# Two local-attention and feed-forward stacks around one grouped-query causal attention layer

A Trainium2 kernel in raw Bass, and a series of changes to it. Each change is traced through the code, then its result is given.

The kernel keeps all 2048 tokens transposed in SBUF and runs a stack of six layers, one middle attention layer, and a second stack of six layers. Each compute engine has its own program, with a `Fori` over the layers, an inner `Fori` over the sequences and four head groups per sequence, peeled at both ends so that scores, softmax and output lag the projections by one or two steps. TensorE writes the eight PSUM banks, ScalarE runs the squares, exponentials, logarithms, Gelus and copies, VectorE does the rotary products, softmax maxima and sums, and residuals, and gpsimd adds `sqsum` and `rotated` and scales the probabilities into `band`. Counting semaphores order everything: each producer increments on completion, and each consumer waits for a count worked out from the layer, the sequence and the group.

## The inputs

The reference program's inputs, by name, type and shape:

~~~text
L0_attn_x: float32 [8, 256, 128]
L0_attn_Wq: float32 [128, 128]
L0_attn_bq: float32 [128]
L0_attn_Wk: float32 [128, 32]
L0_attn_bk: float32 [32]
L0_attn_Wv: float32 [128, 32]
L0_attn_bv: float32 [32]
L0_attn_Wo: float32 [128, 128]
L0_attn_bo: float32 [128]
L0_ffn_Wqkv: float32 [6, 128, 3072]
L0_ffn_q_scale: float32 [6, 64]
L0_ffn_k_scale: float32 [6, 64]
L0_ffn_Wo: float32 [6, 1024, 128]
L0_ffn_ln_g: float32 [6, 128]
L0_ffn_ln_b: float32 [6, 128]
L0_ffn_W1: float32 [6, 128, 682]
L0_ffn_b1: float32 [6, 682]
L0_ffn_W2: float32 [6, 341, 128]
L0_ffn_b2: float32 [6, 128]
~~~

## The kernel

This version passes the check below. Parts that the changes do not touch are left out, as marked.

~~~python
from contextlib import ExitStack
import numpy as np
import concourse.bass as bass
from concourse import mybir
F32 = mybir.dt.float32
BF16 = mybir.dt.bfloat16
ALU = mybir.AluOpType
ACT = mybir.ActivationFunctionType
AX_X = mybir.AxisListType.X
P = 128
DIM = 128
DEPTH = 6
HEADS = 16
DIM_HEAD = 64
HALF = DIM_HEAD // 2
WINDOW = 32
INNER = HEADS * DIM_HEAD
DIM_INNER = int(DIM * 4 * 2 / 3)
QK_SCALE = 8.0
M_HEADS = 16
M_GROUPS = 4
M_DIM = DIM // M_HEADS
M_REP = M_HEADS // M_GROUPS
B = 8
T = 256
TOKENS = B * T
GH = P // HALF
GROUPS = HEADS // GH
STEPS = B * GROUPS
KEYS = 2 * WINDOW
BAND = P + WINDOW
KPAD = T + WINDOW
CHUNK = 512
CHUNKS = TOKENS // CHUNK
SEQ_PER_CHUNK = CHUNK // T
FFN_ROWS = [128, 128, DIM_INNER - 256]
FFN_BLOCKS = len(FFN_ROWS)
MASKED = -1.0e30
LN_EPS = 1e-5
INV_NORM_MAX = 1e12
SQ_SCALE = 2.0**16
LN2 = 0.6931471805599453
M_CHUNK_HEADS = 4
M_CHUNKS = M_HEADS // M_CHUNK_HEADS
def rotary_constants():
    f = np.float32
    half = np.arange(0, DIM_HEAD, 2, dtype=f)
    inv_freq = f(1.0) / np.power(f(10000.0), half / f(DIM_HEAD))
    t = np.arange(T, dtype=f)
    angle = (t[:, None] * inv_freq[None, :]).astype(f)
    base = ((half + f(0.4 * DIM_HEAD)) / f(1.4 * DIM_HEAD)).astype(f)
    power = ((t - f(T // 2)) / f(WINDOW // 2)).astype(f)
    scale = np.power(base[None, :], power[:, None]).astype(f)
    cos, sin = np.cos(angle), np.sin(angle)
    cq, sq = cos * scale * f(QK_SCALE), sin * scale * f(QK_SCALE)
    ck, sk = cos * (f(1.0) / scale), sin * (f(1.0) / scale)
    rows = np.stack([cq, sq, -sq, ck, sk, -sk]).transpose(2, 0, 1)
    return np.ascontiguousarray(np.tile(rows, (GH, 1, 1)).astype(f))
def window_mask():
    a = np.arange(P)[:, None, None] % WINDOW
    window = np.arange(2)[None, :, None] * (P // WINDOW) + np.arange(P)[:, None, None] // WINDOW
    k = np.arange(KEYS)[None, None, :]
    seen = (k >= a) & (k <= a + WINDOW) & ((window > 0) | (k >= WINDOW))
    return np.where(seen, 0.0, MASKED).astype(np.float32)
def middle_rotary():
    f = np.float32
    freq = np.exp(-(np.arange(0, M_DIM, 2, dtype=f) / f(M_DIM)) * np.log(f(10000.0))).astype(f)
    angle = (np.arange(T, dtype=f)[:, None] * freq).astype(f)
    d = np.arange(P) % M_DIM
    cos, sin = np.cos(angle)[:, d // 2].T, np.sin(angle)[:, d // 2].T
    return np.ascontiguousarray(np.stack([cos, np.where(d % 2 == 0, -1.0, 1.0)[:, None] * sin], 1).astype(f))
def constants():
    f = np.float32
    own_head = (np.arange(P)[:, None] // M_DIM == np.arange(M_HEADS)[None, :]).astype(f)
    causal = np.where(np.arange(P)[None, :] <= np.arange(P)[:, None], 0.0, MASKED).astype(f)
    block = (np.arange(P)[:, None] // HALF == np.arange(P)[None, :] // HALF).astype(f)
    return {
        "identity": np.eye(P, dtype=f),
        "centre": (np.eye(P) - 1.0 / P).astype(f),
        "average": np.full((P, P), 1.0 / P, f),
        "same_head": block,
        "rotary": rotary_constants().reshape(P, -1),
        "mask": window_mask().reshape(P, -1),
        "m_rotary": middle_rotary().reshape(P, -1),
        "own_head": own_head,
        "causal": causal,
    }
def build_macaron(nc, io):
    out = io["out"]
    values = constants()
    const_dram = {n: nc.inline_tensor(v, name="const_" + n).ap() for n, v in values.items()}
    with ExitStack() as ctx:
        def sb(name, shape, dt=F32):
            return ctx.enter_context(nc.sbuf_tensor(name, shape, dt))
        def sem(name):
            return ctx.enter_context(nc.semaphore(name))
        ps_pair = [ctx.enter_context(nc.psum_tensor(f"ps_pair{i}", [P, 2, 512], F32)) for i in range(4)]
        bank = [ps_pair[i // 2][:, i % 2, :] for i in range(8)]
        cst = {n: sb("c_" + n, list(v.shape)) for n, v in values.items()}
        ident = cst["identity"]
        rot = cst["rotary"][:, :].rearrange("p (r t) -> p r t", r=6)
        ident_bf = sb("ident_bf", [P, P], BF16)
        mask_bf = sb("mask_bf", [P, 2, KEYS], BF16)
        causal_bf = sb("causal_bf", [P, P], BF16)
        eps_col = sb("eps_col", [P, 1])
        rnorm_col = sb("rnorm_col", [P, 1])
        xT = sb("xT", [P, TOKENS + T])
        baseT = sb("baseT", [P, TOKENS])
        shifted = sb("shifted", [P, TOKENS])
        normed = sb("normed", [P, TOKENS])
        wqkv = sb("wqkv", [P, 3 * INNER])
        wo = sb("wo", [P, INNER // P, DIM])
        w1 = sb("w1", [P, 2 * DIM_INNER])
        w2 = sb("w2", [P, FFN_BLOCKS, DIM])
        ffn_cols = sb("ffn_cols", [P, 3 + 2 * FFN_BLOCKS])
        b1 = ffn_cols[:, 3:].rearrange("p (a m) -> p a m", a=2)
        qk_cols = sb("qk_cols", [P, 4])
        xs = sb("xs", [P, T])
        tab_a = sb("tab_a", [P, 2, 2, T])
        tab_b = sb("tab_b", [P, 2, 2, T])
        squares = sb("squares", [P, 2, 2, T])
        sqsum = sb("sqsum", [P, 2, T])
        rot_a = sb("rot_a", [P, 2, 2, T])
        rot_b = sb("rot_b", [P, 2, 2, T])
        rotated = sb("rotated", [P, 2, 2, T])
        rnorm = sb("rnorm", [P, 2, T])
        qfin = sb("qfin", [P, 2, T])
        kblock = sb("kblock", [P, 2, GH, KPAD])
        nmax = sb("nmax", [P, 2 * GH])
        probs = sb("probs", [P, 2 * GH, KEYS])
        psum_row = sb("psum_row", [P, 2 * GH])
        prec = sb("prec", [P, 2 * GH])
        band = sb("band", [P, 2 * GH, BAND])
        bandT = sb("bandT", [P, GH, P + WINDOW + P])
        vals = sb("vals", [P, 4, 2, GH * DIM_HEAD])
        outT = sb("outT", [P, INNER // P, T])
        f_sq = sb("f_sq", [P, 2, CHUNK])
        f_rstd = sb("f_rstd", [P, 2, CHUNK])
        f_gelu = sb("f_gelu", [P, FFN_BLOCKS, CHUNK])
        f_h = sb("f_h", [P, 2, FFN_BLOCKS, CHUNK])
        m_w = sb("m_w", [P, 4, P])
        m_wk = sb("m_wk", [P, 2 * M_GROUPS * M_DIM])
        m_wo = sb("m_wo", [P, DIM])
        m_bo = sb("m_bo", [P, 1])
        m_brow = sb("m_brow", [1, 4, P])
        m_bin = sb("m_bin", [1, P + 2 * M_GROUPS * M_DIM])
        ones_row = sb("ones_row", [1, T])
        m_h = xs
        m_rot = rot_a[:, :, :, :].rearrange("p a b t -> p (a b t)")
        m_rope = sb("m_rope", [P, 2, T])
        m_kz = kblock[:, :, :, :].rearrange("p a b t -> p (a b t)")
        m_kblock = sb("m_kblock", [P, M_HEADS, T])
        m_v = sb("m_v", [P, 2, M_GROUPS * M_DIM])
        m_nmax = sb("m_nmax", [P, M_CHUNK_HEADS])
        m_sum = sb("m_sum", [P, M_CHUNK_HEADS])
        m_rec = sb("m_rec", [P, M_CHUNK_HEADS])
        m_e = rot_b[:, :, :, :].rearrange("p a b t -> p (a b) t")
        m_pT = rotated[:, :, :, :].rearrange("p a b t -> p (a b t)").rearrange("p (k h q) -> p k h q", k=2, h=M_CHUNK_HEADS)
        m_o = sb("m_o", [P, 2, DIM])
        m_oT = sb("m_oT", [P, T])
        s = {n: sem(n) for n in (
# ... lines 162 to 167 left out
            "rotated_parts", "x_updated", "max_ready", "shifted_scores", "sum_ready", "prec_ready", "qk_final",
            "sqsum_ready", "rotated_ready", "band_ready",
            "f_gate", "f_a", "f_gelued", "f_mixed", "f_y", "f_x",
            "m_copied", "m_qk", "m_parts", "m_roped", "m_kblocked", "m_vdone", "m_vsaved",
# ... lines 172 to 176 left out
        def chunks_before(stack, layer):
            return CHUNKS * (stack * (DEPTH + 1) + 1) + layer * CHUNKS
        def ln_tensor(pe, q, base, src, started):
            def centre(c):
                if started is not None:
                    pe.wait_ge(started[0], started[1] + (c + 1 if started[2] else 0))
                if c >= 2:
                    pe.wait_ge(q["scaled"], base + c - 1)
                pe.matmul(bank[c % 2], cst["centre"][:, :], src[:, c * CHUNK:(c + 1) * CHUNK],
                          start=True, stop=True).then_inc(q["centred"], 1)
            def variance(c):
                pe.wait_ge(q["squared"], base + c + 1)
                if c >= 2:
                    pe.wait_ge(q["logged"], base + c - 1)
                pe.matmul(bank[2 + c % 2], cst["average"][:, :], f_sq[:, c % 2, :],
                          start=True, stop=True).then_inc(q["var"], 1)
# ... lines 193 to 197 left out
        def ln_scalar(act, q, base):
            def square(c):
                act.wait_ge(q["centred"], base + c + 1)
                if c >= 2:
                    act.wait_ge(q["var"], base + c - 1)
                act.activation(f_sq[:, c % 2, :], bank[c % 2], ACT.Square).then_inc(q["squared"], 1)
            def rstd(c):
                act.wait_ge(q["var"], base + c + 1)
                if c >= 2:
                    act.wait_ge(q["scaled"], base + c - 1)
                act.activation(f_rstd[:, c % 2, :], bank[2 + c % 2], ACT.Ln, bias=eps_col[:, 0:1]).then_inc(q["logged"], 1)
                act.wait_ge(q["logged"], base + c + 1)
                act.activation(f_rstd[:, c % 2, :], f_rstd[:, c % 2, :], ACT.Exp, scale=-0.5).then_inc(q["rstd"], 1)
            for c in range(CHUNKS + 1):
                if c < CHUNKS:
                    square(c)
                if c >= 1:
                    rstd(c - 1)
# ... lines 216 to 274 left out
        def _(pe):
            def proj_qk(S0, g, peeled):
                if not (peeled and g == 0):
                    pe.wait_ge(s["rotated_parts"], S0 + g)
                for i in range(2):
                    for p in range(2):
                        at = i * INNER + (2 * g + p) * P
                        mm = pe.matmul(bank[i][:, p * T:(p + 1) * T],
                                       wqkv[:, at:at + P], xs[:, :],
                                       start=True, stop=True)
                mm.then_inc(s["qk_ready"], 1)
            def proj_v(S0, g, peeled):
                if not (peeled and g < 3):
                    pe.wait_ge(s["out_saved"], S0 + g - 2)
                elif g >= 1:
                    pe.wait_ge(s["v_saved"], S0 + g)
                w = wqkv[:, 2 * INNER + g * GH * DIM_HEAD:2 * INNER + (g + 1) * GH * DIM_HEAD]
                for hf in range(2):
                    mm = pe.matmul(bank[6][:, hf * 256:(hf + 1) * 256], xs[:, hf * P:(hf + 1) * P], w, start=True, stop=True)
                mm.then_inc(s["v_ready"], 1)
            def scores(S0, g, n):
                pe.wait_ge(s["qk_final"], S0 + g)
                if n is None or n >= 2:
                    pe.wait_ge(s["shifted_scores"], S0 + g - 1)
                pe.matmul(bank[3].rearrange("p (f h k) -> p f h k", f=2, h=GH), ident_bf[:, :],
# ... lines 300 to 310 left out
            def turn_probs(S0, U0, g, n, after_y):
                pe.wait_ge(s["band_ready"], S0 + g - 1)
                if n is None or n >= 3:
                    pe.wait_ge(s["pt_saved"], S0 + g - 2)
                if after_y:
# ... lines 316 to 324 left out
            def norms(S0, g, peeled):
                pe.wait_ge(s["sqsum_ready"], S0 + g + 1)
                if not (peeled and g == 0):
                    pe.wait_ge(s["ss_logged"], S0 + g)
                pe.matmul(bank[2], cst["same_head"][:, :], sqsum[:, :, :].rearrange("p a t -> p (a t)"),
                          start=True, stop=True).then_inc(s["ss_ready"], 1)
# ... lines 331 to 345 left out
            def project_out(S0, g):
                pe.wait_ge(s["out_saved"], S0 + g - 2)
                for c in range(INNER // P):
                    mm = pe.matmul(bank[7][:, T:2 * T], wo[:, c, :], outT[:, c, :], start=(c == 0), stop=(c == INNER // P - 1))
                mm.then_inc(s["y_ready"], 1)
# ... lines 351 to 366 left out
                def down(c, first_x):
                    pe.wait_ge(s["f_mixed"], (C0 + c + 1) * FFN_BLOCKS)
                    if c < 2:
                        pe.wait_ge(q["scaled"], C0 + CHUNKS)
                    else:
                        pe.wait_ge(s["f_x"], first_x + c - 1)
                    for m, rows in enumerate(FFN_ROWS):
                        mm = pe.matmul(bank[c % 2], w2[0:rows, m, :], f_h[0:rows, c % 2, m, :], start=(m == 0), stop=(m == FFN_BLOCKS - 1))
                    mm.then_inc(s["f_y"], 1)
                return up, down
            def layer_body(stack, layer):
                S0 = stack * DEPTH * STEPS + layer * STEPS
                U0 = stack * DEPTH * (B + 1) + layer * (B + 1)
                Y0 = stack * DEPTH * B + layer * B
                C0 = stack * DEPTH * CHUNKS + layer * CHUNKS
                G0 = stack * DEPTH + layer
                pe.wait_ge(s["w_qkv_loaded"], G0 * 16 + 16)
                pe.wait_ge(s["f_x"], chunks_before(stack, layer))
                pe.wait_ge(s["w_o_loaded"], G0 * 16 + 16)
                attn_unit(S0, U0, Y0, True, False)
                with pe.Fori(1, B) as u:
                    attn_unit(S0 + u * GROUPS, U0 + u, Y0 + u, False, False)
                attn_unit(S0 + B * GROUPS, U0 + B, Y0 + B, False, True)
                pe.wait_ge(s["w_ffn_loaded"], G0 * 64 + 64)
                up, down = feed_forward(C0)
                X0 = chunks_before(stack, layer)
                for c in range(CHUNKS + 1):
                    if c < CHUNKS:
                        up(c)
                    if c >= 1:
                        down(c - 1, X0)
            def attn_unit(S0, U0, Y0, first, last):
                for g in range(GROUPS):
                    has1 = (not first or g >= 1) and not (last and g >= 1)
                    has2 = (not first or g >= 2) and not (last and g >= 2)
                    n = g if first else None
                    if not last:
                        if g == 0:
                            pe.wait_ge(s["xs_ready"], U0 + 1)
                        proj_qk(S0, g, first)
                        proj_v(S0, g, first)
                    if not first and g == 2:
                        project_out(S0, g)
                    if has1:
                        scores(S0, g, n)
                    if has2:
                        turn_probs(S0, Y0, g, n, not first and g == 2)
                    if not last:
                        norms(S0, g, first)
                    if has2:
                        attend(S0, g, n, not last)
            pe.wait_ge(s["consts_loaded"], 16 * len(values))
            pe.wait_ge(s["x_loaded"], 16)
# ... lines 420 to 430 left out
            def mid_unit(u):
# ... lines 432 to 460 left out
                def m_turn(i):
                    hf, c = i // M_CHUNKS, i % M_CHUNKS
                    pe.wait_ge(s["m_probs"], C0 + i + 1)
                    if i >= 1:
                        pe.wait_ge(s["m_tsaved"], C0 + i)
                    for kb in range(hf + 1):
                        for h in range(M_CHUNK_HEADS):
                            mm = pe.transpose(ps_pair[3][:, kb, h * P:(h + 1) * P], m_e[:, h, kb * P:(kb + 1) * P], ident[:, :])
                    mm.then_inc(s["m_turned"], 1)
                def m_attend(i):
                    hf, c = i // M_CHUNKS, i % M_CHUNKS
                    pe.wait_ge(s["m_tsaved"], C0 + i + 1)
                    pe.wait_ge(s["m_vsaved"], u + 1)
                    for h in range(M_CHUNK_HEADS):
                        head = c * M_CHUNK_HEADS + h
                        gr = head // M_REP
                        for kb in range(hf + 1):
                            mm = pe.matmul(bank[0][:, hf * P + head * M_DIM:hf * P + (head + 1) * M_DIM], m_pT[:, kb, h, :],
                                           m_v[:, kb, gr * M_DIM:(gr + 1) * M_DIM], start=(kb == 0), stop=(kb == hf))
                    mm.then_inc(s["m_pv"], 1)
                for i in range(2 * M_CHUNKS + 2):
# ... lines 482 to 495 left out
                pe.wait_ge(s["m_x"], u)
                mid_unit(u)
            ln_tensor(pe, ln_sems["ln_out"], 0, baseT, (s["m_x"], B, False))
            with pe.Fori(0, DEPTH) as layer:
                layer_body(1, layer)
            for c in range(CHUNKS):
                pe.wait_ge(s["out_summed"], CHUNKS + c + 1)
                for i in range(4):
                    t = c * 4 + i
                    mm = pe.transpose(bank[4 + c][:, i * P:(i + 1) * P], baseT[:, t * P:(t + 1) * P], ident[:, :])
                mm.then_inc(s["out_turned"], 1)
        @block.scalar
        def _(act):
            def copy_shifted(u):
                nc.scalar.copy(xs[0:64, :], xT[0:64, bass.ds(u * T, T)])
                nc.scalar.copy(xs[64:P, 1:T], xT[64:P, bass.ds(u * T, T - 1)]).then_inc(s["xs_ready"], 1)
            def step(S0, Y0, u, g, first, last):
                has1 = (not first or g >= 1) and not (last and g >= 1)
                has2 = (not first or g >= 2) and not (last and g >= 2)
                if not last:
                    act.wait_ge(s["qk_ready"], S0 + g + 1)
                    if not (first and g == 0):
                        act.wait_ge(s["sqsum_ready"], S0 + g)
                    nc.scalar.activation(squares[:, :, :, :].rearrange("p a b t -> p a (b t)"), ps_pair[0][:, :, :],
                                         ACT.Square).then_inc(s["squared"], 1)
                    act.wait_ge(s["v_ready"], S0 + g + 1)
                    if not first:
                        act.wait_ge(s["pv_ready"], S0 + g - 3)
                    nc.scalar.copy(vals[:, g, :, :].rearrange("p a n -> p (a n)"), bank[6]).then_inc(s["v_saved"], 1)
                    if g == GROUPS - 1:
                        copy_shifted(u + 1)
                if has1:
                    act.wait_ge(s["shifted_scores"], S0 + g)
                    nc.scalar.activation(probs[:, :, :], probs[:, :, :], ACT.Exp).then_inc(s["exped"], 1)
                if has2:
                    act.wait_ge(s["pt_ready"], S0 + g - 1)
                    if not first or g >= 3:
                        act.wait_ge(s["pv_ready"], S0 + g - 2)
                    nc.scalar.copy(bandT[:, :, 0:P], bank[4].rearrange("p (h q) -> p h q", h=GH))
                    nc.scalar.copy(bandT[:, :, BAND:BAND + P], bank[5].rearrange("p (h q) -> p h q", h=GH))
                    nc.scalar.copy(bandT[:, :, P:BAND], bank[7][:, 0:P].rearrange("p (h q) -> p h q", h=GH)).then_inc(s["pt_saved"], 1)
                if not last:
                    act.wait_ge(s["ss_ready"], S0 + g + 1)
                    if not (first and g == 0):
                        act.wait_ge(s["qk_final"], S0 + g)
                    nc.scalar.activation(rnorm[:, :, :].rearrange("p a t -> p (a t)"), bank[2], ACT.Ln, scale=SQ_SCALE).then_inc(s["ss_logged"], 1)
                    act.wait_ge(s["ss_logged"], S0 + g + 1)
                    nc.scalar.activation(rnorm[:, :, :], rnorm[:, :, :], ACT.Exp, scale=-0.5,
                                         bias=rnorm_col[:, 0:1]).then_inc(s["rnorm_ready"], 1)
                if has2:
                    act.wait_ge(s["pv_ready"], S0 + g - 1)
                    if not first and g == 2:
                        act.wait_ge(s["y_ready"], Y0)
                    gp = (g - 2) % GROUPS
                    nc.scalar.copy(outT[:, 2 * gp:2 * gp + 2, :].rearrange("p a t -> p (a t)"), bank[6]).then_inc(s["out_saved"], 1)
            def layer_body(stack, layer):
                S0 = stack * DEPTH * STEPS + layer * STEPS
                Y0 = stack * DEPTH * B + layer * B
                C0 = stack * DEPTH * CHUNKS + layer * CHUNKS
                G0 = stack * DEPTH + layer
                act.wait_ge(s["f_x"], chunks_before(stack, layer))
                copy_shifted(0)
                for g in range(GROUPS):
                    step(S0, Y0, 0, g, True, False)
                with act.Fori(1, B) as u:
                    for g in range(GROUPS):
                        step(S0 + u * GROUPS, Y0 + u, u, g, False, False)
                for g in range(2):
                    step(S0 + B * GROUPS, Y0 + B, B, g, False, True)
                ln_scalar(act, ln_sems["ln_ffn"], C0)
                act.wait_ge(s["w_ffn_loaded"], G0 * 64 + 64)
                for c in range(CHUNKS):
                    for m, rows in enumerate(FFN_ROWS):
                        act.wait_ge(s["f_gate"], (C0 + c) * FFN_BLOCKS + m + 1)
                        if c >= 1:
                            act.wait_ge(s["f_mixed"], (C0 + c - 1) * FFN_BLOCKS + m + 1)
                        nc.scalar.activation(f_gelu[0:rows, m, :], bank[2 + m][0:rows, :], ACT.Gelu,
                                             bias=b1[0:rows, 1, m:m + 1]).then_inc(s["f_gelued"], 1)
            act.wait_ge(s["consts_ready"], 1)
            ln_scalar(act, ln_sems["ln_in"], 0)
            with act.Fori(0, DEPTH) as layer:
                layer_body(0, layer)
            ln_scalar(act, ln_sems["ln_mid"], 0)
            def mid_unit(u):
                C0 = u * 2 * M_CHUNKS
                act.wait_ge(ln_sems["ln_mid"]["scaled"], CHUNKS)
                nc.scalar.copy(m_h[:, :], xT[:, bass.ds(u * T, T)]).then_inc(s["m_copied"], 1)
                act.wait_ge(s["m_vdone"], u + 1)
                nc.scalar.copy(m_v[:, :, :].rearrange("p a n -> p (a n)"), bank[1][:, 0:64]).then_inc(s["m_vsaved"], 1)
                for i in range(2 * M_CHUNKS):
                    hf = i // M_CHUNKS
                    nk = (hf + 1) * P
                    act.wait_ge(s["m_shifted"], C0 + i + 1)
                    nc.scalar.activation(m_e[:, :, 0:nk], m_e[:, :, 0:nk], ACT.Exp, scale=float(1.0 / np.sqrt(M_DIM))).then_inc(s["m_exped"], 1)
                    act.wait_ge(s["m_turned"], C0 + i + 1)
                    if i >= 1:
                        act.wait_ge(s["m_pv"], C0 + i)
                    nc.scalar.copy(m_pT[:, 0:hf + 1, :, :].rearrange("p k h q -> p k (h q)"),
                                   ps_pair[3][:, 0:hf + 1, :]).then_inc(s["m_tsaved"], 1)
                act.wait_ge(s["m_pv"], C0 + 2 * M_CHUNKS)
                nc.scalar.copy(m_o[:, :, :].rearrange("p a n -> p (a n)"), bank[0][:, 0:256]).then_inc(s["m_osaved"], 1)
                act.wait_ge(s["m_oturned"], u + 1)
                nc.scalar.copy(m_oT[:, :], bank[0][:, 256:512]).then_inc(s["m_otsaved"], 1)
            mid_unit(0)
            with act.Fori(1, B) as u:
                act.wait_ge(s["m_x"], u)
                mid_unit(u)
            ln_scalar(act, ln_sems["ln_out"], 0)
            with act.Fori(0, DEPTH) as layer:
                layer_body(1, layer)
        @block.vector
        def _(dve):
            def tables(G0):
                dve.wait_ge(s["w_scale_loaded"], G0 * 16 + 16)
                for i in range(2):
                    for p in range(2):
                        c = qk_cols[:, 2 * i + p:2 * i + p + 1]
                        nc.vector.tensor_scalar(tab_a[:, i, p, :], rot[:, 3 * i, :], c, None, ALU.mult)
                        last = nc.vector.tensor_scalar(tab_b[:, i, p, :], rot[:, 3 * i + 1 + p, :], c, None, ALU.mult)
                last.then_inc(s["tables_ready"], 1)
                dve.wait_ge(s["tables_ready"], G0 + 1)
            def step(S0, Y0, u, g, first, last):
                has1 = (not first or g >= 1) and not (last and g >= 1)
                if not last:
                    dve.wait_ge(s["squared"], S0 + g + 1)
                    if not (first and g == 0):
                        dve.wait_ge(s["rotated_ready"], S0 + g)
                    qk = ps_pair[0][:, :, :].rearrange("p a n -> p (a n)")
                    nc.vector.tensor_tensor(rot_a[:, :, :, :].rearrange("p a b t -> p (a b t)"), qk,
                                            tab_a[:, :, :, :].rearrange("p a b t -> p (a b t)"), ALU.mult)
                    nc.vector.tensor_tensor(rot_b[:, :, :, :].rearrange("p a b t -> p (a b t)"), qk,
                                            tab_b[:, :, :, :].rearrange("p a b t -> p (a b t)"), ALU.mult).then_inc(s["rotated_parts"], 1)
                if not first and g == 2:
                    dve.wait_ge(s["y_ready"], Y0)
                    at = xT[:, bass.ds((u - 1) * T, T)]
                    nc.vector.tensor_tensor(at, bank[7][:, T:2 * T], at, ALU.add).then_inc(s["x_updated"], 1)
                if has1:
                    dve.wait_ge(s["s_ready"], S0 + g)
                    sc = bank[3].rearrange("p (i k) -> p i k", k=KEYS)
                    nc.vector.tensor_reduce(nmax[:, :], sc, AX_X, ALU.max, negate=True).then_inc(s["max_ready"], 1)
                    dve.wait_ge(s["max_ready"], S0 + g)
                    if not first or g >= 2:
                        dve.wait_ge(s["band_ready"], S0 + g - 1)
                    nc.vector.tensor_tensor(probs[:, :, :], sc, nmax[:, :].unsqueeze(2).broadcast_to((P, 2 * GH, KEYS)),
                                            ALU.add).then_inc(s["shifted_scores"], 1)
# ... lines 641 to 643 left out
                    nc.vector.reciprocal(prec[:, :], psum_row[:, :]).then_inc(s["prec_ready"], 1)
                if not last:
                    dve.wait_ge(s["rotated_ready"], S0 + g + 1)
                    dve.wait_ge(s["rnorm_ready"], S0 + g + 1)
                    if not (first and g == 0):
                        dve.wait_ge(s["s_ready"], S0 + g)
                    nc.vector.scalar_tensor_tensor(out=qfin[:, :, :], in0=rnorm[:, 0:1, :].broadcast_to((P, 2, T)), scalar=INV_NORM_MAX,
# ... lines 651 to 656 left out
            def layer_body(stack, layer):
                S0 = stack * DEPTH * STEPS + layer * STEPS
                Y0 = stack * DEPTH * B + layer * B
                C0 = stack * DEPTH * CHUNKS + layer * CHUNKS
                G0 = stack * DEPTH + layer
                tables(G0)
                for g in range(GROUPS):
                    step(S0, Y0, 0, g, True, False)
                with dve.Fori(1, B) as u:
                    for g in range(GROUPS):
                        step(S0 + u * GROUPS, Y0 + u, u, g, False, False)
                for g in range(3):
                    step(S0 + B * GROUPS, Y0 + B, B, g, False, True)
                dve.wait_ge(s["x_updated"], Y0 + B)
                q = ln_sems["ln_ffn"]
                for c in range(CHUNKS):
                    at = slice(c * CHUNK, (c + 1) * CHUNK)
                    nc.vector.tensor_copy(shifted[0:64, at], xT[0:64, at])
                    nc.vector.tensor_copy(shifted[64:P, at].rearrange("p (b t) -> p b t", t=T)[:, :, 1:T],
                                          xT[64:P, at].rearrange("p (b t) -> p b t", t=T)[:, :, 0:T - 1]).then_inc(q["copied"], 1)
                dve.wait_ge(s["w_ffn_loaded"], G0 * 64 + 64)
                ln_vector(dve, q, C0, normed, True)
                for c in range(CHUNKS + 1):
                    if c < CHUNKS:
                        if c >= 2:
                            dve.wait_ge(s["f_y"], C0 + c - 1)
                        for m, rows in enumerate(FFN_ROWS):
                            n = (C0 + c) * FFN_BLOCKS + m + 1
                            dve.wait_ge(s["f_gelued"], n)
                            dve.wait_ge(s["f_a"], n)
                            nc.vector.scalar_tensor_tensor(out=f_h[0:rows, c % 2, m, :], in0=bank[5 + m][0:rows, :], scalar=b1[0:rows, 0, m:m + 1],
                                                           in1=f_gelu[0:rows, m, :], op0=ALU.add, op1=ALU.mult).then_inc(s["f_mixed"], 1)
                    if c >= 1:
                        dve.wait_ge(s["f_y"], C0 + c)
                        at = xT[:, (c - 1) * CHUNK:c * CHUNK]
                        nc.vector.scalar_tensor_tensor(out=at, in0=bank[(c - 1) % 2], scalar=ffn_cols[:, 2:3], in1=at,
                                                       op0=ALU.add, op1=ALU.add).then_inc(s["f_x"], 1)
            def add_half(stack):
                dve.wait_ge(s["f_x"], chunks_before(stack, DEPTH))
                for c in range(CHUNKS):
                    at = slice(c * CHUNK, (c + 1) * CHUNK)
                    nc.vector.scalar_tensor_tensor(out=baseT[:, at], in0=xT[:, at], scalar=0.5, in1=baseT[:, at],
                                                   op0=ALU.mult, op1=ALU.add).then_inc(s["out_summed"], 1)
# ... lines 700 to 726 left out
            nc.vector.tensor_copy(m_brow[:, 0, :], m_bin[:, 0:128])
            for rows, to, frm in ((P, m_w, m_wk[:, 0:32]), (1, m_brow, m_bin[:, 128:160])):
                for rep in range(M_REP):
                    t3 = to[:, 2, :].rearrange("p (g r d) -> p g r d", r=M_REP, d=M_DIM)[:, :, rep, :]
                    s3 = to[:, 3, :].rearrange("p (g r d) -> p g r d", r=M_REP, d=M_DIM)[:, :, rep, :]
                    f3 = frm.rearrange("p (g d) -> p g d", d=M_DIM)
                    nc.vector.tensor_copy(t3, f3)
                    for a in range(2):
                        last = nc.vector.tensor_copy(s3.rearrange("p g (n two) -> p g n two", two=2)[:, :, :, a],
                                                     f3.rearrange("p g (n two) -> p g n two", two=2)[:, :, :, 1 - a])
            last.then_inc(s["m_prepared"], 1)
            def mid_unit(u):
                C0 = u * 2 * M_CHUNKS
                dve.wait_ge(s["m_qk"], u + 1)
                for i in range(2):
                    nc.vector.tensor_tensor(m_rot[:, i * 512:(i + 1) * 512], bank[i], cst["m_rotary"][:, :], ALU.mult).then_inc(s["m_parts"], 1)
                dve.wait_ge(s["m_parts"], u * 2 + 2)
                parts = m_rot.rearrange("p (i v t) -> p i v t", i=2, v=2)
                nc.vector.tensor_tensor(m_rope[:, :, :], parts[:, :, 0, :], parts[:, :, 1, :], ALU.add).then_inc(s["m_roped"], 1)
                dve.wait_ge(s["m_roped"], u + 1)
                nc.vector.tensor_tensor(m_kblock[:, :, :], m_rope[:, 1:2, :].broadcast_to((P, M_HEADS, T)),
                                        cst["own_head"][:, :].unsqueeze(2).broadcast_to((P, M_HEADS, T)), ALU.mult).then_inc(s["m_kblocked"], 1)
                for i in range(2 * M_CHUNKS):
                    hf = i // M_CHUNKS
                    nk = (hf + 1) * P
                    dve.wait_ge(s["m_scores"], C0 + i + 1)
                    sc = ps_pair[1 + i % 2][:, :, :].rearrange("p a (h k) -> p (a h) k", h=2)[:, :, 0:nk]
                    e = m_e[:, :, 0:nk]
                    nc.vector.tensor_reduce(m_nmax[:, :], sc, AX_X, ALU.max, negate=True).then_inc(s["m_maxed"], 1)
                    dve.wait_ge(s["m_maxed"], C0 + i + 1)
                    if i >= 1:
                        dve.wait_ge(s["m_turned"], C0 + i)
                    nc.vector.tensor_tensor(e, sc, m_nmax[:, :].unsqueeze(2).broadcast_to((P, M_CHUNK_HEADS, nk)), ALU.add).then_inc(s["m_shifted"], 1)
                    dve.wait_ge(s["m_exped"], C0 + i + 1)
                    nc.vector.tensor_reduce(m_sum[:, :], e, AX_X, ALU.add).then_inc(s["m_summed"], 1)
                    dve.wait_ge(s["m_summed"], C0 + i + 1)
                    nc.vector.reciprocal(m_rec[:, :], m_sum[:, :]).then_inc(s["m_recd"], 1)
                    dve.wait_ge(s["m_recd"], C0 + i + 1)
                    nc.vector.tensor_tensor(e, e, m_rec[:, :].unsqueeze(2).broadcast_to((P, M_CHUNK_HEADS, nk)), ALU.mult).then_inc(s["m_probs"], 1)
                dve.wait_ge(s["m_y"], u + 1)
                at = baseT[:, bass.ds(u * T, T)]
                nc.vector.scalar_tensor_tensor(out=at, in0=bank[1][:, T:2 * T], scalar=m_bo[:, 0:1], in1=at,
                                               op0=ALU.add, op1=ALU.add).then_inc(s["m_x"], 1)
            mid_unit(0)
            with dve.Fori(1, B) as u:
                mid_unit(u)
            nc.vector.memset(xs[:, :], 0.0)
            ln_vector_plain(dve, nc, ln_sems["ln_out"], bank, f_rstd, xT, s["f_x"])
            with dve.Fori(0, DEPTH) as layer:
                layer_body(1, layer)
            add_half(1)
            for c in range(CHUNKS):
                dve.wait_ge(s["out_turned"], c + 1)
                nc.vector.tensor_copy(normed[:, c * CHUNK:(c + 1) * CHUNK], bank[4 + c]).then_inc(s["out_kept"], 1)
        @block.gpsimd
        def _(pool):
            def step(S0, g, first, last):
                has1 = (not first or g >= 1) and not (last and g >= 1)
                if not last:
                    pool.wait_ge(s["squared"], S0 + g + 1)
                    if not first or g >= 2:
                        pool.wait_ge(s["band_ready"], S0 + g - 1)
                    if not (first and g == 0):
                        pool.wait_ge(s["ss_ready"], S0 + g)
                    nc.gpsimd.tensor_tensor(sqsum[:, :, :], squares[:, :, 0, :], squares[:, :, 1, :], ALU.add).then_inc(s["sqsum_ready"], 1)
                    pool.wait_ge(s["rotated_parts"], S0 + g + 1)
                    if not (first and g == 0):
                        pool.wait_ge(s["qk_final"], S0 + g)
                    nc.gpsimd.tensor_tensor(rotated[:, :, 0, :], rot_a[:, :, 0, :], rot_b[:, :, 1, :], ALU.add)
                    nc.gpsimd.tensor_tensor(rotated[:, :, 1, :], rot_a[:, :, 1, :], rot_b[:, :, 0, :], ALU.add).then_inc(s["rotated_ready"], 1)
                if has1:
                    if not last:
                        pool.wait_ge(s["rotated_ready"], S0 + g + 1)
                    pool.wait_ge(s["prec_ready"], S0 + g)
                    if not first or g >= 2:
                        pool.wait_ge(s["pt_ready"], S0 + g - 1)
                    for j in range(P // WINDOW):
                        r = slice(j * WINDOW, (j + 1) * WINDOW)
                        to = nc.gpsimd.tensor_tensor(band[r, :, j * WINDOW:j * WINDOW + KEYS], probs[r, :, :],
                                                     prec[r, :].unsqueeze(2).broadcast_to((WINDOW, 2 * GH, KEYS)), ALU.mult)
                    to.then_inc(s["band_ready"], 1)
            def layer_body(stack, layer):
                S0 = stack * DEPTH * STEPS + layer * STEPS
                pool.wait_ge(s["consts_ready"], 1)
                for g in range(GROUPS):
                    step(S0, g, True, False)
                with pool.Fori(1, B) as u:
                    for g in range(GROUPS):
                        step(S0 + u * GROUPS, g, False, False)
                step(S0 + B * GROUPS, 0, False, True)
            for stack in range(2):
                with pool.Fori(0, DEPTH) as layer:
                    layer_body(stack, layer)
def ln_vector_plain(dve, nc, q, bank, f_rstd, dst, done):
    for c in range(CHUNKS):
        dve.wait_ge(q["rstd"], c + 1)
        nc.vector.tensor_tensor(dst[:, c * CHUNK:(c + 1) * CHUNK], bank[c % 2], f_rstd[:, c % 2, :], ALU.mult).then_inc(q["scaled"], 1)
        dve.wait_ge(q["scaled"], c + 1)
        dve.sem_inc(done, 1)
_AS_THEY_ARE = ["L0_attn_x", "L0_attn_Wq", "L0_attn_bq", "L0_attn_Wk", "L0_attn_bk", "L0_attn_Wv", "L0_attn_bv", "L0_attn_Wo",
                "L0_attn_bo", "L0_ffn_Wo", "L0_ffn_W1", "L0_ffn_W2"]
def laid_out(inputs):
    arrays = {n: np.ascontiguousarray(inputs[n]) for n in _AS_THEY_ARE}
    w = np.asarray(inputs["L0_ffn_Wqkv"])
    qk = w[:, :, :2 * INNER].reshape(DEPTH, DIM, 2, GROUPS, GH, 2, HALF).transpose(0, 1, 2, 3, 5, 4, 6)
    arrays["wqkv"] = np.ascontiguousarray(np.concatenate([qk.reshape(DEPTH, DIM, 2 * INNER), w[:, :, 2 * INNER:]], axis=2))
    scales = [np.asarray(inputs[n]).reshape(DEPTH, 2, HALF).transpose(0, 2, 1) for n in ("L0_ffn_q_scale", "L0_ffn_k_scale")]
    arrays["qk_cols"] = np.ascontiguousarray(np.tile(np.concatenate(scales, axis=2), (1, GH, 1)))
    cols = [np.asarray(inputs[n]) for n in ("L0_ffn_ln_g", "L0_ffn_ln_b", "L0_ffn_b2")]
    b1 = np.asarray(inputs["L0_ffn_b1"])
    for part in range(2):
        for m, rows in enumerate(FFN_ROWS):
            o = part * DIM_INNER + m * P
            cols.append(np.pad(b1[:, o:o + rows], ((0, 0), (0, P - rows))))
    arrays["ffn_cols"] = np.ascontiguousarray(np.stack(cols, axis=2))
    return arrays
def kernel(**inputs):
    import concourse.bacc as _bacc
    from concourse.bass_utils import run_bass_kernel_spmd as _run
    nc = _bacc.Bacc("TRN2", target_bir_lowering=False, num_devices=1)
    arrays, io = {}, {}
    for name, a in laid_out(inputs).items():
        arrays[f"in_{name}"] = a
        io[name] = nc.dram_tensor(f"in_{name}", a.shape, mybir.dt.from_np(a.dtype), kind="ExternalInput").ap()
    io["out"] = nc.dram_tensor("out_0", (B, T, DIM), F32, kind="ExternalOutput").ap()
    build_macaron(nc, io)
    r = _run(nc, [arrays], core_ids=[0])
    return r.results[0]["out_0"]
~~~

## The check

Each version is built for the chip and then run in the instruction-level simulator with its race detector on. The run must end, and the outputs must be finite and agree with the reference within bounds. A version can fail by a data race (a PSUM bank conflict among them), a semaphore race, a deadlock, NaN or inf, wrong values, a read of memory that it has not written, or a refusal by the build. The simulator fills memory that was never written with NaN and refuses most reads of bytes that still belong to an earlier tile.

## Change 1, to the kernel above

~~~diff
--- before.py
+++ after.py
@@ -784,8 +784,6 @@
                 has1 = (not first or g >= 1) and not (last and g >= 1)
                 if not last:
                     pool.wait_ge(s["squared"], S0 + g + 1)
-                    if not first or g >= 2:
-                        pool.wait_ge(s["band_ready"], S0 + g - 1)
                     if not (first and g == 0):
                         pool.wait_ge(s["ss_ready"], S0 + g)
                     nc.gpsimd.tensor_tensor(sqsum[:, :, :], squares[:, :, 0, :], squares[:, :, 1, :], ALU.add).then_inc(s["sqsum_ready"], 1)
@@ -795,8 +793,6 @@
                     nc.gpsimd.tensor_tensor(rotated[:, :, 0, :], rot_a[:, :, 0, :], rot_b[:, :, 1, :], ALU.add)
                     nc.gpsimd.tensor_tensor(rotated[:, :, 1, :], rot_a[:, :, 1, :], rot_b[:, :, 0, :], ALU.add).then_inc(s["rotated_ready"], 1)
                 if has1:
-                    if not last:
-                        pool.wait_ge(s["rotated_ready"], S0 + g + 1)
                     pool.wait_ge(s["prec_ready"], S0 + g)
                     if not first or g >= 2:
                         pool.wait_ge(s["pt_ready"], S0 + g - 1)
~~~

The change removes two waits from `step` on gpsimd: the one on `band_ready` before `sqsum` is written, and the one on `rotated_ready` before `band` is written. Two things are to be checked: whether the remaining waits order every rewrite of `sqsum` and `rotated` after their last readers, and whether those left before the `band` write order it after `turn_probs` and the previous `band` write.

`sqsum` is read by the matmul in `norms`, and `pool.wait_ge(s["ss_ready"], S0 + g)` stays before its rewrite. `rotated` is rewritten behind the `qk_final` wait, which stays too. From `g = 2` on, the `pt_ready` wait still precedes `band`, and `turn_probs` had waited for the previous `band_ready`. Those orders hold.

What decides is Pool against itself. The `rotated` adds cover 128 partitions, so core 2 reads partitions 32–47. The `band` product for `j = 1` covers partitions 32–63 alone, and its cores count from there: core 0 reads 32–47. The Trainium skill's GPSIMD Engine Reference says that a core starts the next Pool instruction once its own share is done.

At the peeled `g = 1` with `S0 = 0`, only the wait for `prec_ready` at 1 now stands between the `rotated` adds and `band`. Its chain runs through `s_ready` and `qk_final` at 1, reaching `rotated_ready` 1. DVE waits for `rotated_ready` 2 below the `reciprocal`. Step 1's `rotated` adds and `band` are therefore unordered. They share no bytes, but two cores can read the same 16 partitions at the same time, which the race detector reports as a data race. `band` against step 2's `sqsum` is a second crossing, later in Pool's program.

Verdict: it fails with a data race.

Result: the version failed with a data race.

~~~text
RaceCondition: Serialization hazard (Pool instruction with Q7 core 2 reading SBUF partitions 32-47 then Pool instruction with Q7 core 0 reading SBUF partitions 32-47): the earlier instruction is Pool instruction #11 and engine Pool is only synchronized with Pool instructions through #8 when the current instruction issues; two Q7 cores both reading, or both writing, the same 16 SBUF partitions at the same time can corrupt data and hang the Pool engine (seen on trn2 hardware). Make the Pool engine wait for the earlier instruction's completion before it issues the current one.
Earlier instruction:
[cut]
~~~

## Change 2, to the kernel above

This one passes the check and is taken as given; a later change starts from it.

~~~diff
--- before.py
+++ after.py
@@ -39,6 +39,7 @@
 LN_EPS = 1e-5
 INV_NORM_MAX = 1e12
 SQ_SCALE = 2.0**16
+ACT_SET = "natural_log_exp_and_others"
 LN2 = 0.6931471805599453
 M_CHUNK_HEADS = 4
 M_CHUNKS = M_HEADS // M_CHUNK_HEADS
@@ -96,6 +97,7 @@
             return ctx.enter_context(nc.semaphore(name))
         ps_pair = [ctx.enter_context(nc.psum_tensor(f"ps_pair{i}", [P, 2, 512], F32)) for i in range(4)]
         bank = [ps_pair[i // 2][:, i % 2, :] for i in range(8)]
+        m_out = bank[0].rearrange("p (a n) -> p a n", a=2)[:, :, 0:M_HEADS * (M_DIM + 1)].rearrange("p a (h d) -> p a h d", d=M_DIM + 1)
         cst = {n: sb("c_" + n, list(v.shape)) for n, v in values.items()}
         ident = cst["identity"]
         rot = cst["rotary"][:, :].rearrange("p (r t) -> p r t", r=6)
~~~

## Change 3, on top of change 2

~~~diff
--- before.py
+++ after.py
@@ -97,7 +97,6 @@
             return ctx.enter_context(nc.semaphore(name))
         ps_pair = [ctx.enter_context(nc.psum_tensor(f"ps_pair{i}", [P, 2, 512], F32)) for i in range(4)]
         bank = [ps_pair[i // 2][:, i % 2, :] for i in range(8)]
-        m_out = bank[0].rearrange("p (a n) -> p a n", a=2)[:, :, 0:M_HEADS * (M_DIM + 1)].rearrange("p a (h d) -> p a h d", d=M_DIM + 1)
         cst = {n: sb("c_" + n, list(v.shape)) for n, v in values.items()}
         ident = cst["identity"]
         rot = cst["rotary"][:, :].rearrange("p (r t) -> p r t", r=6)
@@ -555,6 +554,7 @@
                 Y0 = stack * DEPTH * B + layer * B
                 C0 = stack * DEPTH * CHUNKS + layer * CHUNKS
                 G0 = stack * DEPTH + layer
+                nc.scalar.preload_act_table_set(ACT_SET)
                 act.wait_ge(s["f_x"], chunks_before(stack, layer))
                 copy_shifted(0)
                 for g in range(GROUPS):
@@ -573,10 +573,12 @@
                             act.wait_ge(s["f_mixed"], (C0 + c - 1) * FFN_BLOCKS + m + 1)
                         nc.scalar.activation(f_gelu[0:rows, m, :], bank[2 + m][0:rows, :], ACT.Gelu,
                                              bias=b1[0:rows, 1, m:m + 1]).then_inc(s["f_gelued"], 1)
+            nc.scalar.preload_act_table_set(ACT_SET)
             act.wait_ge(s["consts_ready"], 1)
             ln_scalar(act, ln_sems["ln_in"], 0)
             with act.Fori(0, DEPTH) as layer:
                 layer_body(0, layer)
+            nc.scalar.preload_act_table_set(ACT_SET)
             ln_scalar(act, ln_sems["ln_mid"], 0)
             def mid_unit(u):
                 C0 = u * 2 * M_CHUNKS
~~~

The change removes the view `m_out` and adds `preload_act_table_set(ACT_SET)` at the start of the scalar `layer_body`, before `ln_in` and before `ln_mid`. Two things are to be checked: whether the set named by `ACT_SET` serves every function run between a preload and the next `ACT.Gelu`, and whether each activation finds its own set active on every path through the `Fori` loops.

Between the preload in `layer_body` and the Gelus, `copy_shifted`, `step` and `ln_scalar` run copies, `ACT.Square`, `ACT.Exp` and `ACT.Ln`; then come 4 × 3 = 12 `ACT.Gelu`. The Trainium skill's page ScalarE: Activation LUTs puts exp and ln in `natural_log_exp_and_others` and copy in every set. It also states that a back-end pass puts a load before every activation that needs one. `ACT.Square` and `ACT.Gelu` therefore get their set whatever the written call selected.

The layer call lies inside `act.Fori(0, DEPTH)`, so it runs on all six trips of both stacks, on trips 1 to 5 after the previous trip's Gelus. The inner `act.Fori(1, B)` holds only `step`, which has no Gelu. `ln_mid` has its own call, and `ln_out` follows `mid_unit`, which runs copies and `ACT.Exp`.

Each call names a set, with no tile and no `.then_inc`, so every semaphore count stays. ScalarE's queue is strict FIFO. `m_out` was a bare view that no line of the kernel above could name.

Verdict: it passes the check.

Result: the version passed the check.

## Change 4, on top of change 3

~~~diff
--- before.py
+++ after.py
@@ -554,7 +554,6 @@
                 Y0 = stack * DEPTH * B + layer * B
                 C0 = stack * DEPTH * CHUNKS + layer * CHUNKS
                 G0 = stack * DEPTH + layer
-                nc.scalar.preload_act_table_set(ACT_SET)
                 act.wait_ge(s["f_x"], chunks_before(stack, layer))
                 copy_shifted(0)
                 for g in range(GROUPS):
~~~

The change removes the `preload_act_table_set(ACT_SET)` call at the start of the scalar `layer_body`, and keeps the calls before `ln_in` and `ln_mid`. Two things are to be checked: whether the activations in `step` find their set active when the layer `Fori` returns from `ACT.Gelu`, and whether the `ACT.Ln` and `ACT.Exp` in the inner `Fori` find theirs active on every pass.

Each layer trip opens with the two copies of `copy_shifted(0)` and then `ACT.Square`, a copy, `ACT.Ln` and `ACT.Exp` of the peeled `g = 0`. On trip 0 of the first stack, `ln_in` ended in `ACT.Exp`; on trips 1 to 5 the previous trip ended in 12 `ACT.Gelu`. The two entries leave different tables active, and no written call now levels them. The Trainium skill's page ScalarE activation tables says that the back end places loads per block, and its companion says that every activation needing a load gets one before it. So each activation in `step` has a set that serves it on all six trips.

The inner `act.Fori(1, B)` makes 7 trips of four steps. Its functions are `ACT.Square`, copies, `ACT.Exp` and `ACT.Ln`; Gelu comes only after `ln_ffn`. The trip's first `ACT.Exp` and its `ACT.Ln` are covered by the same placement on entry and on repeat.

The removed line held no wait and no `.then_inc`, so `act.wait_ge(s["f_x"], chunks_before(stack, layer))` still stands ahead of `copy_shifted(0)` with its count unchanged.

Verdict: it passes the check.

Result: the version passed the check.
